# A change to a kernel

A Trainium2 kernel in Tile for eight cores. Each change is traced through the code before it is run; then its result is given, and at the end why.

## The inputs

From the reference program:

~~~python
kernel_name = 'mk_flamingo_gated_d1_seqx_r4_356c52'
~~~

The reference program's inputs, by name, type and shape, before any split over the cores:

~~~text
x: bfloat16 [32, 128, 512]
ctx_2048: bfloat16 [32, 128, 512]
g_xattn: bfloat16 [1]
g_ffn: bfloat16 [1]
L0_xattn_q_w: bfloat16 [512, 512]
L0_xattn_q_b: bfloat16 [512]
L0_xattn_k_w: bfloat16 [512, 512]
L0_xattn_k_b: bfloat16 [512]
L0_xattn_v_w: bfloat16 [512, 512]
L0_xattn_v_b: bfloat16 [512]
L0_xattn_k_img_w: bfloat16 [512, 512]
L0_xattn_k_img_b: bfloat16 [512]
L0_xattn_v_img_w: bfloat16 [512, 512]
L0_xattn_v_img_b: bfloat16 [512]
L0_xattn_o_w: bfloat16 [512, 512]
L0_xattn_o_b: bfloat16 [512]
L0_xattn_norm_q_w: bfloat16 [512]
L0_xattn_norm_k_w: bfloat16 [512]
L0_xattn_norm_k_img_w: bfloat16 [512]
L0_ffn_W_fc: bfloat16 [2048, 512]
L0_ffn_W_proj: bfloat16 [512, 2048]
~~~

## The kernel

This version passes the check below.

~~~python
import numpy as np
import concourse.tile as tile
from concourse import mybir
from concourse.masks import make_identity
F32 = mybir.dt.float32
BF16 = mybir.dt.bfloat16
ALU = mybir.AluOpType
ACTF = mybir.ActivationFunctionType
AX = mybir.AxisListType
ALL = ("core_a", "core_b", "hbm")
P = 128
NB = 4
D = 512
HID = 2048
ET_ = mybir.EngineType
SCALE = 1.0 / float(np.sqrt(32.0))
def input_shard_spec():
    return {
        "x": (ALL, None, None),
        "ctx_2048": (ALL, None, None),
        "L0_ffn_W_fc": (ALL, None),
        "L0_ffn_W_proj": (None, ALL),
    }
def kernel(tc, ins, outs):
    nc = tc.nc
    out = outs[0]
    x, ctx = ins["x"], ins["ctx_2048"]
    with (
        tc.sbuf_pool(name="const", bufs=1) as cp,
        tc.sbuf_pool(name="work", bufs=2) as wp,
        tc.psum_pool(name="ps", bufs=1) as pp,
        tc.manual_schedule(engines={ET_.PE, ET_.DVE, ET_.Activation, ET_.Pool}),
    ):
        def hp_tile(shape, name):
            return pp.tile(shape, F32, name=name, tag="hp", bufs=2)
        def u_tile(shape, name):
            return pp.tile(shape, F32, name=name, tag="u", bufs=1)
        def s_tile(shape, name):
            return pp.tile(shape, F32, name=name, tag="s", bufs=4)
        def tp_tile(shape, name, dt=BF16):
            return pp.tile(shape, dt, name=name, tag="tp", bufs=1)
        ctx2 = ctx.rearrange("b t d -> (b t) d")
        xv = x.rearrange("b t d -> t b d")
        ctxT = [cp.tile([P, 4, 256], BF16, name=f"ctxT{h}") for h in range(2)]
        wT = {nm: cp.tile([P, 4, 512], BF16, name="wT_" + nm) for nm in ("k_img_w", "v_img_w", "q_w", "o_w")}
        x_sb = [cp.tile([P, 2, D], BF16, name=f"x_sb{h}") for h in range(2)]
        wf = cp.tile([P, 2, 8, 64], BF16, name="wf")
        wpj = cp.tile([P, 4, 4, 64], BF16, name="wpj")
        wname = {"k": "k_img_w", "q": "q_w", "v": "v_img_w", "o": "o_w"}
        def load_wT(k):
            nc.sync.dma_start_transpose(out=wT[wname[k]][:], in_=ins["L0_xattn_" + wname[k]][:, :])
        vb_bc = cp.tile([P, D], BF16, name="vb_bc")
        ob_bc = cp.tile([P, D], BF16, name="ob_bc")
        nc.sync.dma_start_transpose(out=ctxT[0][:], in_=ctx2[0:256, :])
        nc.scalar.dma_start(out=wf[:], in_=ins["L0_ffn_W_fc"].rearrange("(j p) (g e) -> p j g e", p=P, e=64))
        nc.scalar.preload_act_table_set("natural_log_exp_and_others")
        nc.scalar.dma_start(out=x_sb[0][:], in_=xv[:, 0:2, :])
        load_wT("k")
        load_wT("q")
        nc.sync.dma_start(out=wpj[:], in_=ins["L0_ffn_W_proj"].rearrange("(c p) (g e) -> p c g e", p=P, e=64))
        load_wT("v")
        nc.sync.dma_start(out=vb_bc[:], in_=ins["L0_xattn_v_img_b"][None, :].to_broadcast((P, D)))
        nc.sync.dma_start(out=x_sb[1][:], in_=xv[:, 2:4, :])
        nc.sync.dma_start_transpose(out=ctxT[1][:], in_=ctx2[256:512, :])
        load_wT("o")
        nc.sync.dma_start(out=ob_bc[:], in_=ins["L0_xattn_o_b"][None, :].to_broadcast((P, D)))
        vrow = [cp.tile([4, P], BF16, name="vrow0"), cp.tile([12, P], BF16, name="vrow1")]
        for t, k, nm in ((0, 0, "k_img_b"), (1, 2, "norm_k_img_w"), (1, 1, "norm_q_w"), (1, 0, "q_b")):
            nc.gpsimd.dma_start(out=vrow[t][4 * k : 4 * k + 4, :], in_=ins["L0_xattn_" + nm].rearrange("(c p) -> c p", p=P))
        ident = cp.tile([P, P], BF16, name="ident")
        make_identity(nc, ident[:])
        g_sb = cp.tile([P, 2], BF16, name="g_sb")
        nc.gpsimd.dma_start(out=g_sb[:, 0:1], in_=ins["g_xattn"][None, :].to_broadcast((P, 1)))
        nc.gpsimd.dma_start(out=g_sb[:, 1:2], in_=ins["g_ffn"][None, :].to_broadcast((P, 1)))
        warm = cp.tile([P, 512], BF16, name="warm")
        nc.vector.memset(warm[:], 0.0)
        ones = cp.tile([P, P], BF16, name="ones")
        nc.vector.memset(ones[:], 1.0)
        wps = s_tile([P, 512], "warm")
        for k in range(12):
            nc.tensor.matmul(wps[:], lhsT=warm[:, 0:P], rhs=warm[:], start=True, stop=True)
        inv32 = cp.tile([P, 1], F32, name="inv32")
        nc.vector.memset(inv32[:], 1.0 / 32.0)
        eps_ln = cp.tile([P, 1], F32, name="eps_ln")
        nc.vector.memset(eps_ln[:], 1e-5)
        eps_rms = cp.tile([P, 1], F32, name="eps_rms")
        nc.vector.memset(eps_rms[:], 1e-6)
        eps_ffn = cp.tile([P, 1], F32, name="eps_ffn")
        nc.vector.memset(eps_ffn[:], float(np.finfo(np.float32).eps))
        Ms = []
        for b in range(NB):
            m = cp.tile([P, 4, P], BF16, name=f"M{b}")
            nc.vector.memset(m[:], 0.0)
            Ms.append(m)
        kbias = cp.tile([P, 4], F32, name="kbias")
        kbw = cp.tile([P, 4], F32, name="kbw")
        vec = cp.tile([P, 12], F32, name="vec")
        wqk = cp.tile([P, 4], F32, name="wqk")
        tg = cp.tile([P, 2], F32, name="tg")
        obt = cp.tile([P, D], F32, name="obt")
        x1 = [cp.tile([P, D], F32, name=f"x1_{b}") for b in range(NB)]
        xnT = [cp.tile([P, 4, 256], BF16, name=f"xnT{h}") for h in range(2)]
        kT = [cp.tile([P, 4, 256], BF16, name=f"kT{h}") for h in range(2)]
        qT = [cp.tile([P, 4, 256], BF16, name=f"qT{h}") for h in range(2)]
        V = [cp.tile([P, D], BF16, name=f"V{b}") for b in range(NB)]
        xn2T = [cp.tile([P, 4, P], BF16, name=f"xn2T{b}") for b in range(NB)]
        o_sb = [cp.tile([P, D], BF16, name=f"o_sb{b}") for b in range(NB)]
        mine1 = cp.tile([P, 2, 4, P], BF16, name="mine1")
        mine2 = cp.tile([P, 2, 4, P], BF16, name="mine2")
        every1 = cp.tile([P, 8, 1024], BF16, name="every1")
        every2 = cp.tile([P, 8, 1024], BF16, name="every2")
        W1 = every1[:].rearrange("p r (j c h) -> p r j c h", j=2, c=4)
        W2 = every2[:].rearrange("p r (j d) -> p r j d", j=2)
        def vectors(t):
            n = 4 if t == 0 else 12
            vps = tp_tile([P, n], "vps")
            nc.tensor.transpose(vps[:], vrow[t][:], ident[:n, :n])
            nc.vector.tensor_copy(out=(kbias if t == 0 else vec)[:], in_=vps[:])
            if t == 1:
                nc.vector.scalar_tensor_tensor(out=wqk[:], in0=vec[:, 4:8], scalar=SCALE, in1=vec[:, 8:12], op0=ALU.mult, op1=ALU.mult)
                nc.vector.tensor_tensor(out=kbw[:], in0=wqk[:], in1=kbias[:], op=ALU.mult)
        def gates():
            nc.scalar.activation(out=tg[:], in_=g_sb[:], func=ACTF.Exp, scale=2.0)
            nc.vector.tensor_scalar(out=tg[:], in0=tg[:], scalar1=1.0, scalar2=None, op0=ALU.add)
            nc.vector.reciprocal(out=tg[:], in_=tg[:])
            nc.vector.tensor_scalar(out=tg[:], in0=tg[:], scalar1=-2.0, scalar2=1.0, op0=ALU.mult, op1=ALU.add)
            nc.vector.tensor_scalar(out=obt[:], in0=ob_bc[:], scalar1=tg[:, 0:1], scalar2=None, op0=ALU.mult)
        def residual(b):
            nc.gpsimd.tensor_tensor(out=x1[b][:], in0=x_sb[b // 2][:, b % 2, :], in1=obt[:], op=ALU.add)
        def rstd_of(dst, src, eps, scale=1.0):
            nc.scalar.activation(out=dst, in_=src, func=ACTF.Ln, bias=eps, scale=scale)
            nc.scalar.activation(out=dst, in_=dst, func=ACTF.Exp, scale=-0.5)
        def ln_stats(src):
            st = wp.tile([P, 6], F32, name="st", tag="st", bufs=4)
            nc.vector.bn_stats(out=st[:], in_=src)
            mv = wp.tile([P, 2], F32, name="mv", tag="mv", bufs=4)
            nc.vector.bn_aggr(out=mv[:], in_=st[:])
            return mv
        def ln_rstd(mv):
            rs = wp.tile([P, 1], F32, name="rs", tag="rs", bufs=4)
            rstd_of(rs[:], mv[:, 1:2], eps_ln[:])
            return mv, rs
        def ln_apply(src, mv, rs):
            xn = wp.tile([P, D], BF16, name="xn", tag="xn", bufs=2)
            nc.vector.tensor_scalar(out=xn[:], in0=src, scalar1=mv[:, 0:1], scalar2=rs[:], op0=ALU.subtract, op1=ALU.mult)
            return xn
        def transpose_to(dst, src, on_act):
            tp = tp_tile([P, 4, P], "tp")
            for dk in range(4):
                nc.tensor.transpose(tp[:, dk, :], src[:, dk * P : (dk + 1) * P], ident[:])
            if on_act:
                nc.scalar.activation(out=dst, in_=tp[:], func=ACTF.Copy)
            else:
                nc.vector.tensor_copy(out=dst, in_=tp[:])
        def proj_mm(w, src, o2, alloc, name):
            ps = alloc([P, 2, 256], name + "ps")
            for o1 in range(2):
                ob = 2 * o2 + o1
                for dk in range(4):
                    nc.tensor.matmul(ps[:, o1, :], lhsT=w[:, dk, ob * P : (ob + 1) * P], rhs=src[:, dk, :], start=dk == 0, stop=dk == 3)
            return ps
        def pair_tile(name):
            return wp.tile([P, 4, 256], BF16, name=name, tag=name, bufs=2 if name == "sq" else 1)
        def k_sq(ps, o2, sq):
            for o1 in range(2):
                ob = 2 * o2 + o1
                nc.scalar.activation(out=sq[:, ob, :], in_=ps[:, o1, :], func=ACTF.Square, bias=kbias[:, ob : ob + 1])
        def k_w(ps, o2, kw):
            for o1 in range(2):
                ob = 2 * o2 + o1
                nc.scalar.activation(out=kw[:, ob, :], in_=ps[:, o1, :], func=ACTF.Identity, bias=kbw[:, ob : ob + 1], scale=wqk[:, ob : ob + 1])
        def q_b(ps, o2, qb):
            for o1 in range(2):
                ob = 2 * o2 + o1
                nc.scalar.activation(out=qb[:, ob, :], in_=ps[:, o1, :], func=ACTF.Identity, bias=vec[:, ob : ob + 1])
        def square(pb):
            sq = pair_tile("sq")
            nc.vector.tensor_tensor(out=sq[:], in0=pb[:], in1=pb[:], op=ALU.mult)
            return sq
        def sumsq(sq, alloc):
            ssq = alloc([P, 256], "ssq", F32) if alloc is tp_tile else alloc([P, 256], "ssq")
            for ob in range(4):
                nc.tensor.matmul(ssq[:], lhsT=ones[:], rhs=sq[:, ob, :], start=ob == 0, stop=ob == 3)
            return ssq
        def rms(ssq):
            lnr = wp.tile([P, 256], F32, name="lnr", tag="lnr", bufs=2)
            nc.scalar.activation(out=lnr[:], in_=ssq[:], func=ACTF.Ln, bias=eps_rms[:], scale=1.0 / D)
            r = wp.tile([P, 256], BF16, name="r", tag="r", bufs=2)
            nc.scalar.activation(out=r[:], in_=lnr[:], func=ACTF.Exp, scale=-0.5)
            return r
        def scaled(dst, pb, r):
            nc.vector.tensor_tensor(out=dst[:], in0=pb[:], in1=r[:].unsqueeze(1).to_broadcast((P, 4, 256)), op=ALU.mult)
        def v_proj(b, alloc):
            h, t = b // 2, b % 2
            ps = alloc([P, 512], "vps")
            for dk in range(4):
                nc.tensor.matmul(ps[:], lhsT=ctxT[h][:, dk, t * P : (t + 1) * P], rhs=wT["v_img_w"][:, dk, :], start=dk == 0, stop=dk == 3)
            return ps
        def v_out(b, ps):
            nc.vector.tensor_tensor(out=V[b][:], in0=ps[:], in1=vb_bc[:], op=ALU.add)
        def bc(t):
            return t[:].unsqueeze(2).to_broadcast((P, 16, 64))
        def tern_act(w, pfx, func):
            t = wp.tile([P, 16, 64], BF16, name=pfx, tag=pfx, bufs=1)
            nc.scalar.activation(out=t[:], in_=w[:].rearrange("p a g e -> p (a g) e"), func=func)
            return t
        def tern_scale(w, pfx):
            w3 = w[:].rearrange("p a g e -> p (a g) e")
            asum = wp.tile([P, 16], F32, name=pfx + "as", tag=pfx + "as", bufs=1)
            nc.vector.tensor_reduce(out=asum[:], in_=w3, axis=AX.X, op=ALU.add, apply_absolute_value=True)
            sc = wp.tile([P, 16], BF16, name=pfx + "s", tag=pfx + "s", bufs=1)
            nc.vector.tensor_scalar(out=sc[:], in0=asum[:], scalar1=1.0 / 64.0, scalar2=1e-8, op0=ALU.mult, op1=ALU.max)
            th = wp.tile([P, 16], F32, name=pfx + "th", tag=pfx + "th", bufs=1)
            nc.vector.tensor_scalar(out=th[:], in0=sc[:], scalar1=0.501953125, scalar2=None, op0=ALU.mult)
            return sc, th
        def tern_mask(ab, th):
            nc.vector.tensor_tensor(out=ab[:], in0=ab[:], in1=bc(th), op=ALU.is_gt)
        def tern_signed(sg, sc):
            nc.gpsimd.tensor_tensor(out=sg[:], in0=sg[:], in1=bc(sc), op=ALU.mult)
        def tern_value(ab, sg, eng):
            eng.tensor_tensor(out=ab[:], in0=ab[:], in1=sg[:], op=ALU.mult)
        def mine_of(q, mine, proj, j):
            qv = q[:].rearrange("p (j g) e -> p j (g e)", j=4 if proj else 2)
            tp = tp_tile([P, 4, P], "tpw")
            for c in range(4):
                src = qv[:, c, j * P : (j + 1) * P] if proj else qv[:, j, c * P : (c + 1) * P]
                nc.tensor.transpose(tp[:, c, :], src, ident[:])
            nc.scalar.activation(out=mine[:, j], in_=tp[:], func=ACTF.Copy)
        def scores(b):
            h, tok = b // 2, slice((b % 2) * P, (b % 2 + 1) * P)
            sts = [s_tile([P, 4, P], "S") for _ in range(4)]
            for ob in range(4):
                for i in range(4):
                    r = slice(32 * i, 32 * i + 32)
                    nc.tensor.matmul(sts[i][:, ob, :], lhsT=qT[h][r, ob, tok], rhs=kT[h][r, ob, tok], start=True, stop=True, tile_position=(32 * i, 0))
            return sts
        def maxes(b, sts):
            for i in range(4):
                nc.vector.tensor_reduce(out=Ms[b][:, :, 32 * i : 32 * i + 1], in_=sts[i][:], axis=AX.X, op=ALU.max, negate=True)
        def neg_max(b):
            tp = tp_tile([P, 4, P], "tpm")
            for ob in range(4):
                nc.tensor.transpose(tp[:, ob, :], Ms[b][:, ob, :], ident[:])
            negm = wp.tile([P, 4, P], BF16, name="negm", tag="negm", bufs=2)
            nc.vector.tensor_copy(out=negm[:], in_=tp[:])
            return negm
        def probs(b, negm):
            h, tok = b // 2, slice((b % 2) * P, (b % 2 + 1) * P)
            E = wp.tile([P, 4, 4, P], BF16, name="E", tag="E", bufs=2)
            sts = [s_tile([P, 4, P], "ST") for _ in range(4)]
            for i in range(4):
                nc.tensor.matmul(sts[i][:], lhsT=ones[32 * i : 32 * i + 1, :], rhs=negm[32 * i : 32 * i + 1, :, :], start=True, stop=False, tile_position=(32 * i, 0), skip_group_check=True)
            for ob in range(4):
                for i in range(4):
                    r = slice(32 * i, 32 * i + 32)
                    nc.tensor.matmul(sts[i][:, ob, :], lhsT=kT[h][r, ob, tok], rhs=qT[h][r, ob, tok], start=False, stop=True, tile_position=(32 * i, 0), skip_group_check=True)
            for i in range(4):
                nc.scalar.activation(out=E[:, i], in_=sts[i][:], func=ACTF.Exp)
            return E
        def weighted(b, E):
            L = tp_tile([P, 4, P], "L", F32)
            UT = u_tile([P, 4, P], "UT")
            for i in range(4):
                r = slice(32 * i, 32 * i + 32)
                nc.tensor.matmul(L[r, :, :], lhsT=ones[:, 0:32], rhs=E[:, i], start=True, stop=True, tile_position=(0, 32 * i))
            for ob in range(4):
                for i in range(4):
                    r = slice(32 * i, 32 * i + 32)
                    hd = ob * 4 + i
                    nc.tensor.matmul(UT[r, ob, :], lhsT=V[b][:, 32 * hd : 32 * hd + 32], rhs=E[:, i, ob, :], start=True, stop=True, tile_position=(0, 32 * i))
            rL = wp.tile([P, 4, P], F32, name="rL", tag="rL", bufs=2)
            nc.scalar.activation(out=rL[:], in_=L[:], func=ACTF.Ln)
            nc.scalar.activation(out=rL[:], in_=rL[:], func=ACTF.Exp, scale=-1.0)
            return UT, rL
        def normalise(UT, rL):
            aT = wp.tile([P, 4, P], BF16, name="aT", tag="aT", bufs=2)
            nc.vector.tensor_tensor(out=aT[:], in0=UT[:], in1=rL[:], op=ALU.mult)
            return aT
        def o_proj(b, aT):
            op = u_tile([P, 512], "op")
            for ob in range(4):
                nc.tensor.matmul(op[:], lhsT=aT[:, ob, :], rhs=wT["o_w"][:, ob, :], start=ob == 0, stop=ob == 3)
            return op
        def o_res(b, op):
            nc.vector.scalar_tensor_tensor(out=x1[b][:], in0=op[:], scalar=tg[:, 0:1], in1=x1[b][:], op0=ALU.mult, op1=ALU.add)
        hs, h2s, r2s = {}, {}, {}
        def ffn_in(b, parts, eng):
            if b not in hs:
                hs[b] = wp.tile([P, 16, P], BF16, name="h", tag="h", bufs=3)
                h2s[b] = wp.tile([P, 16, P], BF16, name="h2", tag="h2", bufs=2)
            h, h2 = hs[b], h2s[b]
            for q in parts:
                hp = hp_tile([P, 4, P], "hp")
                for k in range(4):
                    kk = 4 * q + k
                    for dk in range(4):
                        nc.tensor.matmul(hp[:, k, :], lhsT=W1[:, kk // 2, kk % 2, dk, :], rhs=xn2T[b][:, dk, :], start=dk == 0, stop=dk == 3)
                hr = wp.tile([P, 4, P], BF16, name="hr", tag="hr", bufs=3)
                nc.scalar.activation(out=hr[:], in_=hp[:], func=ACTF.Relu)
                sl = slice(4 * q, 4 * q + 4)
                nc.vector.tensor_tensor(out=h[:, sl, :], in0=hr[:], in1=hr[:], op=ALU.mult)
                eng.tensor_tensor(out=h2[:, sl, :], in0=h[:, sl, :], in1=h[:, sl, :], op=ALU.mult)
        def ffn_rms(b):
            h2 = h2s[b]
            ssq = hp_tile([P, P], "fssq")
            for k in range(16):
                g = k % 4
                nc.tensor.matmul(ssq[32 * g : 32 * g + 32, :], lhsT=ones[:, 0:32], rhs=h2[:, k, :], start=k < 4, stop=k >= 12, tile_position=(0, 32 * g))
            ssb = wp.tile([P, P], F32, name="ssb", tag="ssb", bufs=2)
            nc.vector.tensor_copy(out=ssb[:], in_=ssq[:])
            return ssb
        def ffn_r2(b, ssb):
            sp = tp_tile([P, 1], "sp", F32)
            nc.tensor.matmul(sp[:], lhsT=ssb[:], rhs=inv32[:], start=True, stop=True)
            r = wp.tile([P, 1], F32, name="r2", tag="r2", bufs=4)
            rstd_of(r[:], sp[:], eps_ffn[:], scale=1.0 / HID)
            nc.vector.tensor_tensor(out=r[:], in0=r[:], in1=tg[:, 1:2], op=ALU.mult)
            r2s[b] = r
        def ffn_mm(b, y, lo, hi, ks):
            for kk in ks:
                nc.tensor.matmul(y[:], lhsT=hs[b][:, kk, :], rhs=W2[:, kk // 2, kk % 2, lo:hi], start=kk == 0, stop=kk == 15)
        def ffn_out(b, y, lo, hi):
            nc.vector.scalar_tensor_tensor(out=o_sb[b][:, lo:hi], in0=y[:], scalar=r2s[b][:], in1=x1[b][:, lo:hi], op0=ALU.mult, op1=ALU.add)
        wk, wq = wT["k_img_w"], wT["q_w"]
        ab1 = tern_act(wf, "ab1", ACTF.Abs)
        sc1, th1 = tern_scale(wf, "w1")
        mv = [ln_stats(x_sb[0][:, t, :]) for t in range(2)]
        ln = [ln_rstd(mv[t]) for t in range(2)]
        vectors(0)
        sg1 = tern_act(wf, "sg1", ACTF.Sign)
        xn = [ln_apply(x_sb[0][:, t, :], *ln[t]) for t in range(2)]
        kp = [proj_mm(wk, ctxT[0], 0, s_tile, "k"), proj_mm(wk, ctxT[0], 1, s_tile, "k")]
        ksq = pair_tile("sq")
        k_sq(kp[0], 0, ksq)
        k_sq(kp[1], 1, ksq)
        tern_signed(sg1, sc1)
        vectors(1)
        for t in range(2):
            transpose_to(xnT[0][:, :, t * P : (t + 1) * P], xn[t], False)
        kw = pair_tile("kw")
        k_w(kp[0], 0, kw)
        tern_mask(ab1, th1)
        qp = [proj_mm(wq, xnT[0], 0, s_tile, "q")]
        ssq = sumsq(ksq, tp_tile)
        qp.append(proj_mm(wq, xnT[0], 1, s_tile, "q"))
        kr = rms(ssq)
        qb = pair_tile("qb")
        q_b(qp[0], 0, qb)
        k_w(kp[1], 1, kw)
        q_b(qp[1], 1, qb)
        tern_value(ab1, sg1, nc.vector)
        scaled(kT[0], kw, kr)
        vp = v_proj(0, u_tile)
        qsq = square(qb)
        v_out(0, vp)
        kp = [proj_mm(wk, ctxT[1], 0, hp_tile, "k")]
        ssq = sumsq(qsq, tp_tile)
        qr = rms(ssq)
        mv = [ln_stats(x_sb[1][:, t, :]) for t in range(2)]
        ln = [ln_rstd(mv[t]) for t in range(2)]
        kp.append(proj_mm(wk, ctxT[1], 1, hp_tile, "k"))
        scaled(qT[0], qb, qr)
        ksq = pair_tile("sq")
        kw = pair_tile("kw")
        k_sq(kp[0], 0, ksq)
        k_sq(kp[1], 1, ksq)
        k_w(kp[0], 0, kw)
        k_w(kp[1], 1, kw)
        with tc.collective(replica_groups=[list(range(8))], shared_outs=[every1[:], every2[:]], sems=2) as cc:
            s1, s2 = cc.sems
            st = scores(0)
            maxes(0, st)
            for j in range(2):
                mine_of(ab1, mine1, False, j)
            cc.remote_dma_broadcast_einops(every1[:], mine1[:].rearrange("p j c h -> p (j c h)"), remote_sem=s1, repeat="R p f -> S p R f")
            vp = v_proj(1, u_tile)
            negm = neg_max(0)
            E = probs(0, negm)
            xn = [ln_apply(x_sb[1][:, t, :], *ln[t]) for t in range(2)]
            v_out(1, vp)
            ssq = sumsq(ksq, hp_tile)
            for t in range(2):
                transpose_to(xnT[1][:, :, t * P : (t + 1) * P], xn[t], False)
            ab2 = tern_act(wpj, "ab2", ACTF.Abs)
            sg2 = tern_act(wpj, "sg2", ACTF.Sign)
            st = scores(1)
            sc2, th2 = tern_scale(wpj, "w2")
            tern_signed(sg2, sc2)
            UT, rL = weighted(0, E)
            kr = rms(ssq)
            maxes(1, st)
            qp = [proj_mm(wq, xnT[1], 0, hp_tile, "q"), proj_mm(wq, xnT[1], 1, hp_tile, "q")]
            qb = pair_tile("qb")
            q_b(qp[0], 0, qb)
            q_b(qp[1], 1, qb)
            negm = neg_max(1)
            aT = normalise(UT, rL)
            E = probs(1, negm)
            o_mm = o_proj(0, aT)
            qsq = square(qb)
            gates()
            tern_mask(ab2, th2)
            residual(0)
            tern_value(ab2, sg2, nc.gpsimd)
            residual(1)
            o_res(0, o_mm)
            mv = ln_stats(x1[0][:])
            ssq = sumsq(qsq, hp_tile)
            qr = rms(ssq)
            ln = ln_rstd(mv)
            scaled(kT[1], kw, kr)
            scaled(qT[1], qb, qr)
            vp = v_proj(2, hp_tile)
            xn = ln_apply(x1[0][:], *ln)
            v_out(2, vp)
            st = scores(2)
            transpose_to(xn2T[0][:], xn, True)
            maxes(2, st)
            UT, rL = weighted(1, E)
            for j in range(2):
                mine_of(ab2, mine2, True, j)
            cc.remote_dma_broadcast_einops(every2[:], mine2[:].rearrange("p j c h -> p (j c h)"), remote_sem=s2, repeat="R p f -> S p R f")
            cc.wait_inc(s1, 16, acquire=[every1[:]])
            cc.wait_inc(s2, 16, acquire=[every2[:]])
        residual(2)
        residual(3)
        pieces = {(0, 0): (0, D), (1, 0): (0, D), (2, 0): (0, D), (3, 0): (0, 256), (3, 1): (256, 512)}
        rcv = {k: cp.tile([P, 8, hi - lo], BF16, name=f"rcv{k[0]}{k[1]}") for k, (lo, hi) in pieces.items()}
        outv = out.rearrange("(r b) t d -> t r b d", r=8)
        with tc.collective(replica_groups=[list(range(8))], shared_outs=[t[:] for t in rcv.values()], sems=len(pieces)) as cc:
            sem = dict(zip(pieces, cc.sems))
            def emit(b, c, y):
                lo, hi = pieces[b, c]
                ffn_out(b, y, lo, hi)
                cc.remote_dma_broadcast_einops(rcv[b, c][:], o_sb[b][:, lo:hi], remote_sem=sem[b, c], repeat="R p f -> S p R f")
            ffn_in(0, (0, 1), nc.gpsimd)
            negm = neg_max(2)
            aT = normalise(UT, rL)
            E = probs(2, negm)
            o_mm = o_proj(1, aT)
            o_res(1, o_mm)
            mv = ln_stats(x1[1][:])
            ffn_in(0, (2,), nc.gpsimd)
            ln = ln_rstd(mv)
            xn = ln_apply(x1[1][:], *ln)
            st = scores(3)
            vp = v_proj(3, u_tile)
            v_out(3, vp)
            maxes(3, st)
            UT, rL = weighted(2, E)
            ffn_in(0, (3,), nc.gpsimd)
            transpose_to(xn2T[1][:], xn, True)
            ffn_in(1, (0,), nc.gpsimd)
            negm = neg_max(3)
            aT = normalise(UT, rL)
            E = probs(3, negm)
            o_mm = o_proj(2, aT)
            o_res(2, o_mm)
            mv = ln_stats(x1[2][:])
            ffn_in(1, (1, 2), nc.gpsimd)
            ssb = ffn_rms(0)
            ln = ln_rstd(mv)
            xn = ln_apply(x1[2][:], *ln)
            UT, rL = weighted(3, E)
            ffn_in(1, (3,), nc.gpsimd)
            ffn_r2(0, ssb)
            transpose_to(xn2T[2][:], xn, True)
            aT = normalise(UT, rL)
            o_mm = o_proj(3, aT)
            o_res(3, o_mm)
            mv = ln_stats(x1[3][:])
            ffn_in(2, (0, 1), nc.gpsimd)
            ln = ln_rstd(mv)
            xn = ln_apply(x1[3][:], *ln)
            y = u_tile([P, 512], "y")
            ffn_mm(0, y, 0, D, range(0, 16))
            emit(0, 0, y)
            ssb = ffn_rms(1)
            transpose_to(xn2T[3][:], xn, True)
            ffn_in(2, (2, 3), nc.gpsimd)
            ffn_r2(1, ssb)
            y = s_tile([P, 512], "y")
            ffn_mm(1, y, 0, D, range(0, 16))
            emit(1, 0, y)
            ffn_in(3, (0, 1, 2, 3), nc.vector)
            ssb = ffn_rms(2)
            ffn_r2(2, ssb)
            y = s_tile([P, 512], "y")
            ffn_mm(2, y, 0, D, range(0, 16))
            emit(2, 0, y)
            ssb = ffn_rms(3)
            y = s_tile([P, 256], "y3")
            ffn_mm(3, y, 0, 256, range(0, 8))
            ffn_r2(3, ssb)
            ffn_mm(3, y, 0, 256, range(8, 16))
            emit(3, 0, y)
            y = s_tile([P, 256], "y3")
            ffn_mm(3, y, 256, 512, range(0, 16))
            emit(3, 1, y)
            for k in pieces:
                cc.wait_inc(sem[k], 16, acquire=[rcv[k][:]])
        for k, (lo, hi) in pieces.items():
            nc.sync.dma_start(out=outv[:, :, k[0], lo:hi], in_=rcv[k][:])
~~~

## The check

Each version is built for the chip and then run in the instruction-level simulator with its race detector on. The run must end, and the outputs must be finite and agree with the reference within bounds. A version can fail by a data race, a semaphore race, a deadlock, NaN or inf, wrong values, a read of memory that it has not written, or a refusal by the build. The simulator fills memory that was never written with NaN and refuses most reads of bytes that still belong to an earlier tile. Tile gives a tile its slot at its first write; tiles of one tag take their slots in the order in which the code first writes them, while other ready work may be reordered; a deadlock over slots is found when the kernel is built. The race detector takes semaphore waits and drains, with what follows from them, as order. Queue order serves between TensorE's matmuls and transposes, except in the row-tile case below; on another engine it does not order a compute instruction's write after an earlier compute instruction's read, whatever the distance. It also counts as data races, when nothing orders them, two engines on one PSUM bank and 32-partition quadrant, reads included; two matmuls from different row tiles of one tiling mode into one bank and quadrant; and two Pool instructions in which different Q7 cores both read or both write the same 16 partitions, the cores being counted from each operand's start partition. A wait on an engine's compute instruction covers its earlier compute instructions. Most reads of SBUF or PSUM bytes last written under another tensor's name are refused, padding included.

## Change 1, to the kernel above

~~~diff
--- before.py
+++ after.py
@@ -49,8 +49,7 @@
         wname = {"k": "k_img_w", "q": "q_w", "v": "v_img_w", "o": "o_w"}
         def load_wT(k):
             nc.sync.dma_start_transpose(out=wT[wname[k]][:], in_=ins["L0_xattn_" + wname[k]][:, :])
-        vb_bc = cp.tile([P, D], BF16, name="vb_bc")
-        ob_bc = cp.tile([P, D], BF16, name="ob_bc")
+        ob_row = cp.tile([1, D], BF16, name="ob_row")
         nc.sync.dma_start_transpose(out=ctxT[0][:], in_=ctx2[0:256, :])
         nc.scalar.dma_start(out=wf[:], in_=ins["L0_ffn_W_fc"].rearrange("(j p) (g e) -> p j g e", p=P, e=64))
         nc.scalar.preload_act_table_set("natural_log_exp_and_others")
@@ -59,13 +58,12 @@
         load_wT("q")
         nc.sync.dma_start(out=wpj[:], in_=ins["L0_ffn_W_proj"].rearrange("(c p) (g e) -> p c g e", p=P, e=64))
         load_wT("v")
-        nc.sync.dma_start(out=vb_bc[:], in_=ins["L0_xattn_v_img_b"][None, :].to_broadcast((P, D)))
         nc.sync.dma_start(out=x_sb[1][:], in_=xv[:, 2:4, :])
         nc.sync.dma_start_transpose(out=ctxT[1][:], in_=ctx2[256:512, :])
         load_wT("o")
-        nc.sync.dma_start(out=ob_bc[:], in_=ins["L0_xattn_o_b"][None, :].to_broadcast((P, D)))
-        vrow = [cp.tile([4, P], BF16, name="vrow0"), cp.tile([12, P], BF16, name="vrow1")]
-        for t, k, nm in ((0, 0, "k_img_b"), (1, 2, "norm_k_img_w"), (1, 1, "norm_q_w"), (1, 0, "q_b")):
+        nc.sync.dma_start(out=ob_row[:], in_=ins["L0_xattn_o_b"][None, :])
+        vrow = [cp.tile([4, P], BF16, name="vrow0"), cp.tile([16, P], BF16, name="vrow1")]
+        for t, k, nm in ((0, 0, "k_img_b"), (1, 2, "norm_k_img_w"), (1, 1, "norm_q_w"), (1, 0, "q_b"), (1, 3, "v_img_b")):
             nc.gpsimd.dma_start(out=vrow[t][4 * k : 4 * k + 4, :], in_=ins["L0_xattn_" + nm].rearrange("(c p) -> c p", p=P))
         ident = cp.tile([P, P], BF16, name="ident")
         make_identity(nc, ident[:])
@@ -95,6 +93,7 @@
         kbias = cp.tile([P, 4], F32, name="kbias")
         kbw = cp.tile([P, 4], F32, name="kbw")
         vec = cp.tile([P, 12], F32, name="vec")
+        vbT = cp.tile([P, 4], BF16, name="vbT")
         wqk = cp.tile([P, 4], F32, name="wqk")
         tg = cp.tile([P, 2], F32, name="tg")
         obt = cp.tile([P, D], F32, name="obt")
@@ -112,11 +111,14 @@
         W1 = every1[:].rearrange("p r (j c h) -> p r j c h", j=2, c=4)
         W2 = every2[:].rearrange("p r (j d) -> p r j d", j=2)
         def vectors(t):
-            n = 4 if t == 0 else 12
+            n = 4 if t == 0 else 16
             vps = tp_tile([P, n], "vps")
             nc.tensor.transpose(vps[:], vrow[t][:], ident[:n, :n])
-            nc.vector.tensor_copy(out=(kbias if t == 0 else vec)[:], in_=vps[:])
-            if t == 1:
+            if t == 0:
+                nc.vector.tensor_copy(out=kbias[:], in_=vps[:])
+            else:
+                nc.vector.tensor_copy(out=vec[:], in_=vps[:, 0:12])
+                nc.vector.tensor_copy(out=vbT[:], in_=vps[:, 12:16])
                 nc.vector.scalar_tensor_tensor(out=wqk[:], in0=vec[:, 4:8], scalar=SCALE, in1=vec[:, 8:12], op0=ALU.mult, op1=ALU.mult)
                 nc.vector.tensor_tensor(out=kbw[:], in0=wqk[:], in1=kbias[:], op=ALU.mult)
         def gates():
@@ -124,7 +126,12 @@
             nc.vector.tensor_scalar(out=tg[:], in0=tg[:], scalar1=1.0, scalar2=None, op0=ALU.add)
             nc.vector.reciprocal(out=tg[:], in_=tg[:])
             nc.vector.tensor_scalar(out=tg[:], in0=tg[:], scalar1=-2.0, scalar2=1.0, op0=ALU.mult, op1=ALU.add)
-            nc.vector.tensor_scalar(out=obt[:], in0=ob_bc[:], scalar1=tg[:, 0:1], scalar2=None, op0=ALU.mult)
+        def out_bias():
+            ps = hp_tile([P, 512], "ob")
+            nc.tensor.matmul(ps[:], lhsT=ones[0:1, :], rhs=ob_row[:], start=True, stop=False)
+            for ob in range(4):
+                nc.tensor.matmul(ps[:], lhsT=vbT[:, ob : ob + 1].to_broadcast((P, P)), rhs=wT["o_w"][:, ob, :], start=False, stop=ob == 3)
+            nc.scalar.activation(out=obt[:], in_=ps[:], func=ACTF.Copy, scale=tg[:, 0:1])
         def residual(b):
             nc.gpsimd.tensor_tensor(out=x1[b][:], in0=x_sb[b // 2][:, b % 2, :], in1=obt[:], op=ALU.add)
         def rstd_of(dst, src, eps, scale=1.0):
@@ -144,8 +151,8 @@
             xn = wp.tile([P, D], BF16, name="xn", tag="xn", bufs=2)
             nc.vector.tensor_scalar(out=xn[:], in0=src, scalar1=mv[:, 0:1], scalar2=rs[:], op0=ALU.subtract, op1=ALU.mult)
             return xn
-        def transpose_to(dst, src, on_act):
-            tp = tp_tile([P, 4, P], "tp")
+        def transpose_to(dst, src, on_act, tag="tp"):
+            tp = pp.tile([P, 4, P], BF16, name="tp", tag=tag, bufs={"tp": 1, "u": 1, "hp": 2}[tag])
             for dk in range(4):
                 nc.tensor.transpose(tp[:, dk, :], src[:, dk * P : (dk + 1) * P], ident[:])
             if on_act:
@@ -173,10 +180,9 @@
             for o1 in range(2):
                 ob = 2 * o2 + o1
                 nc.scalar.activation(out=qb[:, ob, :], in_=ps[:, o1, :], func=ACTF.Identity, bias=vec[:, ob : ob + 1])
-        def square(pb):
-            sq = pair_tile("sq")
-            nc.vector.tensor_tensor(out=sq[:], in0=pb[:], in1=pb[:], op=ALU.mult)
-            return sq
+        def square(pb, o2, sq):
+            sl = slice(2 * o2, 2 * o2 + 2)
+            nc.vector.tensor_tensor(out=sq[:, sl, :], in0=pb[:, sl, :], in1=pb[:, sl, :], op=ALU.mult)
         def sumsq(sq, alloc):
             ssq = alloc([P, 256], "ssq", F32) if alloc is tp_tile else alloc([P, 256], "ssq")
             for ob in range(4):
@@ -192,12 +198,12 @@
             nc.vector.tensor_tensor(out=dst[:], in0=pb[:], in1=r[:].unsqueeze(1).to_broadcast((P, 4, 256)), op=ALU.mult)
         def v_proj(b, alloc):
             h, t = b // 2, b % 2
-            ps = alloc([P, 512], "vps")
+            ps = tp_tile([P, 512], "vps", F32) if alloc is tp_tile else alloc([P, 512], "vps")
             for dk in range(4):
                 nc.tensor.matmul(ps[:], lhsT=ctxT[h][:, dk, t * P : (t + 1) * P], rhs=wT["v_img_w"][:, dk, :], start=dk == 0, stop=dk == 3)
             return ps
         def v_out(b, ps):
-            nc.vector.tensor_tensor(out=V[b][:], in0=ps[:], in1=vb_bc[:], op=ALU.add)
+            nc.scalar.activation(out=V[b][:], in_=ps[:], func=ACTF.Copy)
         def bc(t):
             return t[:].unsqueeze(2).to_broadcast((P, 16, 64))
         def tern_act(w, pfx, func):
@@ -219,18 +225,20 @@
             nc.gpsimd.tensor_tensor(out=sg[:], in0=sg[:], in1=bc(sc), op=ALU.mult)
         def tern_value(ab, sg, eng):
             eng.tensor_tensor(out=ab[:], in0=ab[:], in1=sg[:], op=ALU.mult)
-        def mine_of(q, mine, proj, j):
+        def mine_of(q, mine, proj, j, on_act):
             qv = q[:].rearrange("p (j g) e -> p j (g e)", j=4 if proj else 2)
             tp = tp_tile([P, 4, P], "tpw")
             for c in range(4):
                 src = qv[:, c, j * P : (j + 1) * P] if proj else qv[:, j, c * P : (c + 1) * P]
                 nc.tensor.transpose(tp[:, c, :], src, ident[:])
-            nc.scalar.activation(out=mine[:, j], in_=tp[:], func=ACTF.Copy)
+            if on_act:
+                nc.scalar.activation(out=mine[:, j], in_=tp[:], func=ACTF.Copy)
+            else:
+                nc.vector.tensor_copy(out=mine[:, j], in_=tp[:])
         def scores(b):
             h, tok = b // 2, slice((b % 2) * P, (b % 2 + 1) * P)
             sts = [s_tile([P, 4, P], "S") for _ in range(4)]
-            for ob in range(4):
-                for i in range(4):
+            for ob, i in [(ob, 2 * i2 + i1) for i2 in range(2) for ob in range(4) for i1 in range(2)]:
                     r = slice(32 * i, 32 * i + 32)
                     nc.tensor.matmul(sts[i][:, ob, :], lhsT=qT[h][r, ob, tok], rhs=kT[h][r, ob, tok], start=True, stop=True, tile_position=(32 * i, 0))
             return sts
@@ -327,103 +335,117 @@
         mv = [ln_stats(x_sb[0][:, t, :]) for t in range(2)]
         ln = [ln_rstd(mv[t]) for t in range(2)]
         vectors(0)
-        sg1 = tern_act(wf, "sg1", ACTF.Sign)
         xn = [ln_apply(x_sb[0][:, t, :], *ln[t]) for t in range(2)]
         kp = [proj_mm(wk, ctxT[0], 0, s_tile, "k"), proj_mm(wk, ctxT[0], 1, s_tile, "k")]
+        for t in range(2):
+            transpose_to(xnT[0][:, :, t * P : (t + 1) * P], xn[t], False, "u" if t else "tp")
         ksq = pair_tile("sq")
         k_sq(kp[0], 0, ksq)
         k_sq(kp[1], 1, ksq)
+        vectors(1)
+        sg1 = tern_act(wf, "sg1", ACTF.Sign)
         tern_signed(sg1, sc1)
-        vectors(1)
-        for t in range(2):
-            transpose_to(xnT[0][:, :, t * P : (t + 1) * P], xn[t], False)
-        kw = pair_tile("kw")
-        k_w(kp[0], 0, kw)
         tern_mask(ab1, th1)
         qp = [proj_mm(wq, xnT[0], 0, s_tile, "q")]
         ssq = sumsq(ksq, tp_tile)
         qp.append(proj_mm(wq, xnT[0], 1, s_tile, "q"))
         kr = rms(ssq)
-        qb = pair_tile("qb")
+        qb, qsq = pair_tile("qb"), pair_tile("sq")
         q_b(qp[0], 0, qb)
+        square(qb, 0, qsq)
+        q_b(qp[1], 1, qb)
+        square(qb, 1, qsq)
+        kw = pair_tile("kw")
+        k_w(kp[0], 0, kw)
+        tern_value(ab1, sg1, nc.gpsimd)
+        vp = v_proj(0, u_tile)
+        ssq = sumsq(qsq, tp_tile)
+        qr = rms(ssq)
         k_w(kp[1], 1, kw)
-        q_b(qp[1], 1, qb)
-        tern_value(ab1, sg1, nc.vector)
+        mv = [ln_stats(x_sb[1][:, t, :]) for t in range(2)]
+        gates()
+        scaled(qT[0], qb, qr)
         scaled(kT[0], kw, kr)
-        vp = v_proj(0, u_tile)
-        qsq = square(qb)
         v_out(0, vp)
         kp = [proj_mm(wk, ctxT[1], 0, hp_tile, "k")]
-        ssq = sumsq(qsq, tp_tile)
-        qr = rms(ssq)
-        mv = [ln_stats(x_sb[1][:, t, :]) for t in range(2)]
-        ln = [ln_rstd(mv[t]) for t in range(2)]
-        kp.append(proj_mm(wk, ctxT[1], 1, hp_tile, "k"))
-        scaled(qT[0], qb, qr)
-        ksq = pair_tile("sq")
-        kw = pair_tile("kw")
-        k_sq(kp[0], 0, ksq)
-        k_sq(kp[1], 1, ksq)
-        k_w(kp[0], 0, kw)
-        k_w(kp[1], 1, kw)
         with tc.collective(replica_groups=[list(range(8))], shared_outs=[every1[:], every2[:]], sems=2) as cc:
             s1, s2 = cc.sems
             st = scores(0)
+            kp.append(proj_mm(wk, ctxT[1], 1, hp_tile, "k"))
+            ksq, kw = pair_tile("sq"), pair_tile("kw")
+            k_sq(kp[0], 0, ksq)
+            k_w(kp[0], 0, kw)
+            k_sq(kp[1], 1, ksq)
+            k_w(kp[1], 1, kw)
+            mine_of(ab1, mine1, False, 0, False)
+            mine_of(ab1, mine1, False, 1, False)
             maxes(0, st)
-            for j in range(2):
-                mine_of(ab1, mine1, False, j)
+            ln = [ln_rstd(mv[t]) for t in range(2)]
             cc.remote_dma_broadcast_einops(every1[:], mine1[:].rearrange("p j c h -> p (j c h)"), remote_sem=s1, repeat="R p f -> S p R f")
-            vp = v_proj(1, u_tile)
             negm = neg_max(0)
             E = probs(0, negm)
             xn = [ln_apply(x_sb[1][:, t, :], *ln[t]) for t in range(2)]
+            ssq = sumsq(ksq, u_tile)
+            for t in range(2):
+                transpose_to(xnT[1][:, :, t * P : (t + 1) * P], xn[t], False, "hp")
+            kr = rms(ssq)
+            vp = v_proj(1, tp_tile)
             v_out(1, vp)
-            ssq = sumsq(ksq, hp_tile)
-            for t in range(2):
-                transpose_to(xnT[1][:, :, t * P : (t + 1) * P], xn[t], False)
+            qp = [proj_mm(wq, xnT[1], 0, hp_tile, "q")]
+            st = scores(1)
+            qp.append(proj_mm(wq, xnT[1], 1, hp_tile, "q"))
+            maxes(1, st)
+            UT, rL = weighted(0, E)
+            qb, qsq = pair_tile("qb"), pair_tile("sq")
+            q_b(qp[0], 0, qb)
+            q_b(qp[1], 1, qb)
+            out_bias()
+            negm = neg_max(1)
+            aT = normalise(UT, rL)
+            square(qb, 0, qsq)
+            square(qb, 1, qsq)
+            E = probs(1, negm)
+            o_mm = o_proj(0, aT)
+            residual(0)
+            ssq = sumsq(qsq, hp_tile)
+            qr = rms(ssq)
+            scaled(kT[1], kw, kr)
+            o_res(0, o_mm)
+            scaled(qT[1], qb, qr)
+            st = scores(2)
+            mv = ln_stats(x1[0][:])
+            ln = ln_rstd(mv)
+            vp = v_proj(2, hp_tile)
+            v_out(2, vp)
+            UT, rL = weighted(1, E)
+            xn = ln_apply(x1[0][:], *ln)
+            residual(1)
             ab2 = tern_act(wpj, "ab2", ACTF.Abs)
             sg2 = tern_act(wpj, "sg2", ACTF.Sign)
-            st = scores(1)
+            maxes(2, st)
+            transpose_to(xn2T[0][:], xn, True)
             sc2, th2 = tern_scale(wpj, "w2")
             tern_signed(sg2, sc2)
-            UT, rL = weighted(0, E)
-            kr = rms(ssq)
-            maxes(1, st)
-            qp = [proj_mm(wq, xnT[1], 0, hp_tile, "q"), proj_mm(wq, xnT[1], 1, hp_tile, "q")]
-            qb = pair_tile("qb")
-            q_b(qp[0], 0, qb)
-            q_b(qp[1], 1, qb)
-            negm = neg_max(1)
+            tern_mask(ab2, th2)
+            tern_value(ab2, sg2, nc.gpsimd)
+            residual(2)
+            residual(3)
+            ffn_in(0, (0,), nc.gpsimd)
+            negm = neg_max(2)
             aT = normalise(UT, rL)
-            E = probs(1, negm)
-            o_mm = o_proj(0, aT)
-            qsq = square(qb)
-            gates()
-            tern_mask(ab2, th2)
-            residual(0)
-            tern_value(ab2, sg2, nc.gpsimd)
-            residual(1)
-            o_res(0, o_mm)
-            mv = ln_stats(x1[0][:])
-            ssq = sumsq(qsq, hp_tile)
-            qr = rms(ssq)
+            E = probs(2, negm)
+            o_mm = o_proj(1, aT)
+            o_res(1, o_mm)
+            mv = ln_stats(x1[1][:])
+            ffn_in(0, (1, 2), nc.gpsimd)
             ln = ln_rstd(mv)
-            scaled(kT[1], kw, kr)
-            scaled(qT[1], qb, qr)
-            vp = v_proj(2, hp_tile)
-            xn = ln_apply(x1[0][:], *ln)
-            v_out(2, vp)
-            st = scores(2)
-            transpose_to(xn2T[0][:], xn, True)
-            maxes(2, st)
-            UT, rL = weighted(1, E)
+            xn = ln_apply(x1[1][:], *ln)
+            st = scores(3)
             for j in range(2):
-                mine_of(ab2, mine2, True, j)
+                mine_of(ab2, mine2, True, j, True)
             cc.remote_dma_broadcast_einops(every2[:], mine2[:].rearrange("p j c h -> p (j c h)"), remote_sem=s2, repeat="R p f -> S p R f")
             cc.wait_inc(s1, 16, acquire=[every1[:]])
             cc.wait_inc(s2, 16, acquire=[every2[:]])
-        residual(2)
-        residual(3)
         pieces = {(0, 0): (0, D), (1, 0): (0, D), (2, 0): (0, D), (3, 0): (0, 256), (3, 1): (256, 512)}
         rcv = {k: cp.tile([P, 8, hi - lo], BF16, name=f"rcv{k[0]}{k[1]}") for k, (lo, hi) in pieces.items()}
         outv = out.rearrange("(r b) t d -> t r b d", r=8)
@@ -433,17 +455,6 @@
                 lo, hi = pieces[b, c]
                 ffn_out(b, y, lo, hi)
                 cc.remote_dma_broadcast_einops(rcv[b, c][:], o_sb[b][:, lo:hi], remote_sem=sem[b, c], repeat="R p f -> S p R f")
-            ffn_in(0, (0, 1), nc.gpsimd)
-            negm = neg_max(2)
-            aT = normalise(UT, rL)
-            E = probs(2, negm)
-            o_mm = o_proj(1, aT)
-            o_res(1, o_mm)
-            mv = ln_stats(x1[1][:])
-            ffn_in(0, (2,), nc.gpsimd)
-            ln = ln_rstd(mv)
-            xn = ln_apply(x1[1][:], *ln)
-            st = scores(3)
             vp = v_proj(3, u_tile)
             v_out(3, vp)
             maxes(3, st)
~~~

### Trace

1. The hunks in order.
- Constants: `vb_bc` and `ob_bc` go. `ob_row` [1,512] comes. `vrow1` grows to 16 rows, with `v_img_b` in rows 12..15.
- `vbT` [P,4] BF16 is added, and `vectors(1)` copies columns 12..15 into it.
- `gates` loses the `obt` line. `out_bias` builds `obt` from five matmuls in one `hp` bank.
- `transpose_to` takes a tag. `square` works by halves. `v_proj` may use `tp`. `v_out` becomes a ScalarE copy without bias. `mine_of` takes `on_act`. `scores` changes its loop order.
- The main sequence is reordered: `tern_value` for `ab1` goes to Pool, and `residual(2)`, `residual(3)`, `ffn_in(0, (0,))`, `ffn_in(0, (1, 2))` and `scores(3)` move into the first collective.
- The second collective loses those calls and starts at `v_proj(3, u_tile)`.

2. Bias algebra. Is dropping the V bias the same function? Each softmax row sums to 1, so the bias adds `v_b` to every attention row, and after the output projection it is `v_b @ o_w^T`. `vbT[p, ob]` is channel 128*ob+p, from row 12+ob of `vrow1`. `wT["o_w"][:, ob, :]` carries that same input channel on its partitions. The stationary operand is one column broadcast 128 times, so every output row holds the sum. `ob_row` through `ones[0:1, :]` adds `o_b` with start=True; the four others accumulate over the same 512 columns, one 2 KiB bank. The ScalarE copy scales by `tg[:, 0:1]`, as `o_res` scales the rest. The values close.

3. Operands. The transpose of [16,128] with `ident[:16, :16]` gives a [128,16] BF16 result of even count, so pairs stay aligned. The copy from `vps[:, 12:16]` starts at byte 24, a multiple of the element size, which the Trainium skill's PSUM page asks of a read. `out_bias` has a zero step in the stationary columns, which is inside the range that the TensorE page gives for fast weight load. The five matmuls run in one queue; the K=1 one is not of the same tiling mode as the 128-row ones. No fault shows here.

4. Writers before readers. `gates()` precedes `out_bias()`, which precedes `residual(0)`. `vectors(1)` writes `vbT` before `out_bias`. `ob_row` is filled by DMA at the start. `vrow1` is filled by four DMAs of four rows each, 16 rows in all. These close.

5. PSUM slots: `hp` 2, `u` 1, `s` 4, `tp` 1, eight banks. Could a slot be asked for while its reader comes later on the same queue?
- `u`: the `xnT[0]` t=1 transpose is copied, then `v_proj(0)` is read by `v_out(0)`, then `ssq` is read by `rms`, then `UT` by `normalise`, then `op` by `o_res`, then `UT` of block 1.
- `s`: `kp` 0 and 1 and `qp` 0 and 1 fill four; `q_b` and `k_w` read all four before `scores(0)`. `probs(0)` comes after `maxes(0, st)`.
- `hp`: `kp` 0 and 1 are read by `k_sq` and `k_w`; then two transposes, two `qp`, then `out_bias` after both `q_b`, then `ssq`, `v_proj(2)`, and the `ffn_in` tiles.
- `tp`: every tile is copied out or read before the next.
- `scores(3)` takes four `s` banks after the `Exp` reads of `probs(2)`; `maxes(3, st)` in the second collective reads them, with no `s` request in between.
No cycle appears.

6. SBUF rotation. `sq` has two slots: `ksq`, `qsq`, then `ksq` again after `sumsq` of the first. `kw` and `qb` have one each; the second `k_w` comes after `scaled(kT[0], ...)`, and the second `q_b` after `scaled(qT[0], ...)`. `E` has two slots, and `weighted(0)` precedes `probs(2)`. These are ordinary tiles, whose orders Tile generates.

7. The `scores` order gives (0,0),(0,1),(1,0)…(3,1), then (0,2)…(3,3). All 16 pairs are kept, and each row tile i writes its own bank `sts[i]`. It closes. Pool's `tern_value` on `ab1` starts all operands at partition 0, so each core keeps its own 16 partitions.

8. The moved `ffn_in`. Its matmul reads `lhsT=W1[:, kk // 2, kk % 2, dk, :]`, and `W1` is a view of `every1`. For q=0, kk runs 0..3, so ranks r=0 and r=1 are read. For q=1, ranks 2 and 3; for q=2, ranks 4 and 5. Who writes them? Only `cc.remote_dma_broadcast_einops(every1[:], ..., remote_sem=s1, ...)` on each of the eight cores; the arrival here is counted on `s1`.
Where is the wait? `cc.wait_inc(s1, 16, acquire=[every1[:]])` is the second to last line of the collective. In the changed text `ffn_in(0, (0,), nc.gpsimd)` and `ffn_in(0, (1, 2), nc.gpsimd)` stand before it, with `neg_max(2)`, `probs(2)`, `o_proj(1)`, `scores(3)` and both `mine_of(ab2, ...)` around them. Before the change, every `ffn_in` stood after this wait.

9. Could another order cover it? The PE queue is under `tc.manual_schedule`, so it keeps code order: `ffn_in` q=0 is issued before the wait. `acquire` of `every1` comes later in the trace, so a dependency tracker sees the earlier matmuls as readers that the acquire must follow; it cannot make them follow the acquire. The local send completing says nothing about rank 1's write into this core. Nor do `mine1` or `s2` order a peer's write before this core's PE. The DMA page states that data is known to have landed only when the semaphore's full count has arrived, and no earlier instruction waits on `s1`. So 12 of the 16 kk blocks (48 of 64 `dk` matmuls for block 0 halves 0..2 times four) read bytes that peers may still be writing.

10. Correction to the count in step 9: q=0,1,2 gives kk 0..11, each with four `dk`, so 48 matmuls out of 64. The conclusion is unchanged.

11. What shows first? The broadcast of `mine1` is sent before `neg_max(0)`, and three blocks of attention work lie between, so the bytes have probably arrived and finite data would be read. The race detector still finds remote writes to `every1` and TensorE reads with no wait between. Were the bytes not there, the read would meet unwritten memory. How the builder treats a shared output read before its acquire is not shown.

12. The rest: `every2` is read only by `ffn_mm`, after both waits. `ffn_in(0, (3,))` is after `s1`'s wait too. `rcv` waits are untouched.

13. Weighing: the bias algebra, slots and operands close. The reads of `every1` ahead of `cc.wait_inc(s1, 16, ...)` hold on every schedule. The forecast is a data race between the peers' writes and the early feed-forward matmuls, with an unwritten read as the next possibility.

Verdict before the run: it fails with a data race (chance of passing: 5 in 100).

### Result

The version failed with a data race.

~~~text
concourse.bass_interp.WorkerRaceCondition: Worker process crashed during simulation: 1 (exit code 1), 2 (exit code 1), 3 (exit code 1), 4 (exit code 1), 6 (exit code 1), 7 (exit code 1), 8 (exit code 1)
Worker 1 raised bass_rust.RaceCondition: Multi-core race on every1_207: prior op issued by core 0, current op issued by core 0 (detected on core 0)
READ(every1_207) without proper synchronization with prior op WRITE(every1_207) that updates collective_0_88 to 10, but this READ only waited on collective_0_88 >= 0.
Prior Instruction I-426 :  PL RemoteDMABroadcastHostgenTriggerAnt wait:S[monotonic_255]>=R[Pool_monotonic_255_cnt] out=[dt.bfloat16@every1_207_set:[[8192, 128], [1, 8192]]] in=[dt.bfloat16@mine1_205_set:[[1024, 128], [1, 1024]]] contiguous_bytes=2048 remote_sem=101 remote_sem_name=collective_0_88 local_sem_update=SyncUpdate(sync_type='semaphore', id=129, ant_name='DMAHOSTGEN1_88', update_mode='sem-add-imm', update_value=16, update_reg=None) src_stride_d=0 src_stride_i=262144 src_stride_j=0 dst_stride_s=2048 dst_stride_i=262144 dst_stride_j=0 dim_i=128 dim_j=1 dst_shared=False cce=0 cce_dtype=0 [cut]
Current Instruction I-2071 :  PE Ldweights wait:S[DMAHOSTGEN1_88]>=16 in=[dt.bfloat16@every1_207_set:[[8192, 128], [1, 128]]] tile_size=(128, 128) tile_position=(0, 0)  layer=timed_kernel
Prior Instruction Traceback:
File "kernel.py", line 384, in kernel
cc.remote_dma_broadcast_einops(every1[:], mine1[:].rearrange("p j c h -> p (j c h)"), remote_sem=s1, repeat="R p f -> S p R f")
~~~

## Trying a fix

Step 8 found this: I-2071, a PE `Ldweights` of `every1_207`, waited for `collective_0_88` >= 0, while core 0's own broadcast I-426 brings it to 10. The acquire must precede `ffn_in(0, (0,), nc.gpsimd)`, the first reader of `W1`; moving the declaration keeps the early feed-forward.

~~~diff
--- before.py
+++ after.py
@@ -431,4 +431,5 @@
             residual(2)
             residual(3)
+            cc.wait_inc(s1, 16, acquire=[every1[:]])
             ffn_in(0, (0,), nc.gpsimd)
             negm = neg_max(2)
@@ -445,5 +446,4 @@
                 mine_of(ab2, mine2, True, j, True)
             cc.remote_dma_broadcast_einops(every2[:], mine2[:].rearrange("p j c h -> p (j c h)"), remote_sem=s2, repeat="R p f -> S p R f")
-            cc.wait_inc(s1, 16, acquire=[every1[:]])
             cc.wait_inc(s2, 16, acquire=[every2[:]])
         pieces = {(0, 0): (0, D), (1, 0): (0, D), (2, 0): (0, D), (3, 0): (0, 256), (3, 1): (256, 512)}
~~~

Eight senders add 2 each, so every read of `W1` now waits for all 16. Each core issues its `mine1` broadcast before that wait, so no circle between cores arises, and the later `mine2` send depends only on first sends. No tile or slot order changes. The remaining risk is a second fault that the race hid, in the reordered PSUM use or in `out_bias`; the tags and writers traced show none. Chance of passing: 88 in 100.

The patched version passed the check.

The pass confirms that with the acquire above the first `W1` read the reported race is gone and no second fault appears in the check; the patched version was not run on a chip. The patch cures the fault and keeps the early `ffn_in` calls in place. The forecast's "depends only on first sends" is too narrow: the `mine2` send also needs this core's own `ab2` work. The declaration could equally stand directly after the `every1` broadcast.

## Why change 1 failed

By the tools' settled rule, `cc.wait_inc` as called here executes nothing and makes this core's later accesses of the acquired buffer wait, not its earlier ones. Before the change, every `ffn_in` stood after it. The change puts `ffn_in(0, (0,), nc.gpsimd)` and `ffn_in(0, (1, 2), nc.gpsimd)` above the call that acquires `every1`, so their reads of `W1` got no wait on `s1`.

On a chip this can do harm: the Trainium skill's DMA page says only the full count means all data has landed, so these weights may be stale or partial. No chip run is shown.

The trace in hindsight. Steps 8 and 9 decided it: the `W1` reads stand above the declaration and nothing earlier waits on `s1`. Recounted, q = 0, 1, 2 gives kk 0..11 and 48 of 64 matmuls, as stated.

Step 1 is false: "The second collective loses those calls" includes `residual(2)` and `residual(3)`, which stood between the two collectives, outside the second.

Step 9 says that the acquire "must follow" the earlier matmuls; that is the dependency tracker's order, and the call itself executes nothing. Step 13 forecast a race with the peers' writes; the reported write is core 0's own, though the reads of the peers' slots stand above the same declaration.

Step 11 says that "three blocks of attention work lie between"; up to the first `ffn_in` the code has block 0, block 1 only as far as `weighted(1, E)`, and block 2 only as far as `maxes(2, st)`. It also guessed that the bytes "have probably arrived"; the runs do not settle it. Its doubt about a shared output read before its acquire is settled: the program built, and the read got no wait on the collective's semaphore. The unwritten read it feared was not reported. The patched version orders those reads after the full count, and its pass is consistent with steps 2 to 7.

To carry over. When reads of a broadcast's destination move earlier, check that each still follows, in code order, the `cc.wait_inc` that acquires that buffer; the call protects only later accesses.
